# A change to a kernel

A Trainium2 kernel in Tile for eight cores. Each change is traced through the code before it is run; then its result is given, and at the end why.

## The inputs

From the reference program:

~~~python
kernel_name = 'mk_decoder_postln_d1_seqx_r4_14c534'
~~~

The reference program's inputs, by name, type and shape, before any split over the cores:

~~~text
x: bfloat16 [4, 512, 256]
ctx_1024: bfloat16 [4, 512, 256]
L0_attn_Wq: bfloat16 [256, 128]
L0_attn_Wk: bfloat16 [256, 128]
L0_attn_Wg1: bfloat16 [256, 16]
L0_attn_Wg2: bfloat16 [16, 128]
L0_attn_Wv: bfloat16 [256, 256]
L0_attn_Wg: bfloat16 [256, 256]
L0_attn_bg: bfloat16 [256]
L0_attn_Wo: bfloat16 [256, 256]
L0_xattn_W_q: bfloat16 [256, 256]
L0_xattn_W_k: bfloat16 [256, 256]
L0_xattn_W_v: bfloat16 [256, 256]
L0_xattn_W_o: bfloat16 [256, 256]
L0_xattn_b_o: bfloat16 [256]
L0_ffn_W_r: bfloat16 [256, 256]
L0_ffn_W_k: bfloat16 [256, 256]
L0_ffn_W_v: bfloat16 [256, 256]
L0_ffn_mu_r: bfloat16 [256]
L0_ffn_mu_k: bfloat16 [256]
~~~

## The kernel

This version passes the check below.

~~~python
import numpy as np
import concourse.bass as bass
import concourse.tile as tile
from concourse import mybir
from concourse.libnrt import PhysicalAddress, get_dma_mask_from_physical, logical_to_physical_core_id
BF = mybir.dt.bfloat16
F32 = mybir.dt.float32
ACTF = mybir.ActivationFunctionType
ALU = mybir.AluOpType
AX = mybir.AxisListType
GROUPS = [list(range(8))]
def input_shard_spec():
    b = (("core_a", "core_b"), None, None)
    return {"x": b, "ctx_1024": b}
def _consts():
    p = np.arange(128)
    ident = np.eye(128)
    ones = np.ones((128, 128))
    ones128 = np.full((128, 128), 1.0 / 128.0)
    later = (p[:, None] > p[None, :]).astype(np.float64)
    ind = (p[:, None] // 8 == np.arange(16)[None, :]).astype(np.float64)
    bd = (p[:, None] // 8 == np.arange(256)[None, :] // 16).astype(np.float64)
    return np.concatenate([ident, ones, ones128, later, ind, bd], axis=1)
def _np_bf16(a):
    import ml_dtypes
    return np.ascontiguousarray(a).astype(ml_dtypes.bfloat16)
def kernel(tc: tile.TileContext, ins: dict, outs: list) -> None:
    nc = tc.nc
    out = outs[0]
    cst_d = nc.inline_tensor(_np_bf16(_consts()), name="cst_tab")
    qm = (np.arange(128)[:, None] // 16 == np.arange(8)[None, :]).astype(np.float64)
    qmask_d = nc.inline_tensor(_np_bf16(np.repeat(qm[:, :, None], 128, axis=2)), name="qmask_tab")
    core = np.zeros((8, 128, 1))
    core[1::2] = 1.0
    core_d = nc.inline_tensor(core.astype(np.float32), name="core_tab")
    from contextlib import ExitStack
    V, A, G = nc.vector, nc.scalar, nc.gpsimd
    mm = nc.tensor.matmul
    with ExitStack() as es:
        sb = es.enter_context(tc.sbuf_pool(name="sb", bufs=1))
        ps2 = es.enter_context(tc.psum_pool(name="ps2", bufs=2))
        ps = es.enter_context(tc.psum_pool(name="ps", bufs=3))
        psa = es.enter_context(tc.psum_pool(name="psa", bufs=1))
        def S(shape, dt, name):
            return sb.tile(shape, dt, name=name)
        def P2(shape, name, dt=F32):
            return ps2.tile(shape, dt, name=name, tag="big")
        def P1(shape, name, dt=F32):
            return ps.tile(shape, dt, name=name, tag="one")
        def PA(shape, name, dt=F32):
            return psa.tile(shape, dt, name=name, tag="av")
        es.enter_context(tc.manual_schedule())
        todo = []
        def at(t, fn, *a):
            todo.append((t, len(todo), fn, a))
        epsc = S([128, 1], F32, "epsc")
        eps8 = S([128, 1], F32, "eps8")
        c40 = S([128, 1], F32, "c40")
        mhalf = S([128, 1], F32, "mhalf")
        G.memset(mhalf[:], -0.5)
        zero = S([128, 128], BF, "zero")
        wg1 = S([128, 2, 128], BF, "wg1")
        wg2 = S([128, 128], BF, "wg2")
        recv = S([128, 2], BF, "recv")
        every = [S([128, 8, 256], BF, f"every{T}") for T in range(2)]
        V.memset(wg1[:], 0.0)
        V.memset(wg2[:], 0.0)
        V.memset(epsc[:], 1e-5)
        V.memset(eps8[:], 8e-5)
        V.memset(c40[:], 40.0)
        V.memset(zero[:], 0.0)
        V.memset(recv[:], 0.0)
        rows = S([1, 8, 256], BF, "rows")
        x_d, c_d = ins["x"], ins["ctx_1024"]
        cst = S([128, 784], BF, "cst")
        xo = S([128, 2, 256], BF, "xo")
        xp = S([128, 2, 256], BF, "xp")
        ctx = S([128, 4, 256], BF, "ctx")
        flag = S([128, 1], F32, "flag")
        def wload(eng, name, cols, key):
            t = S([128, 2, cols], BF, name)
            eng.dma_start(out=t[:], in_=ins[key][:, :].rearrange("(n p) c -> p n c", p=128))
            return t
        def bload(eng, name, key):
            t = S([128, 256], BF, name)
            eng.dma_start(out=t[:], in_=ins[key][None, :].to_broadcast((128, 256)))
            return t
        wv = wload(nc.scalar, "wv", 256, "L0_attn_Wv")
        nc.scalar.dma_start(out=cst[:, 0:128], in_=cst_d[:, 0:128])
        nc.scalar.dma_start(out=wg1[:, :, 0:16], in_=ins["L0_attn_Wg1"][:, :].rearrange("(n p) c -> p n c", p=128))
        nc.scalar.dma_start(out=wg2[0:16, :], in_=ins["L0_attn_Wg2"][:, :])
        nc.scalar.preload_act_table_set("natural_log_exp_and_others")
        pid = nc.sync.partition_id()
        half = pid % 2
        nc.sync.dma_start(out=xo[:], in_=x_d[0, bass.ds(half * 256, 256), :].rearrange("(n p) c -> p n c", p=128))
        nc.sync.dma_start(out=xp[:], in_=x_d[0, 0:256, :].rearrange("(n p) c -> p n c", p=128))
        wk = wload(nc.sync, "wk", 128, "L0_attn_Wk")
        wq = wload(nc.sync, "wq", 128, "L0_attn_Wq")
        nc.sync.dma_start(out=flag[:], in_=core_d[bass.ds(pid, 1), :, :].rearrange("a p c -> p (a c)"))
        wg = wload(nc.sync, "wg", 256, "L0_attn_Wg")
        bg = bload(nc.sync, "bg", "L0_attn_bg")
        nc.sync.dma_start(out=ctx[:], in_=c_d[0].rearrange("(n p) c -> p n c", p=128))
        xwk = wload(nc.sync, "xwk", 256, "L0_xattn_W_k")
        xwv = wload(nc.sync, "xwv", 256, "L0_xattn_W_v")
        wo = wload(nc.sync, "wo", 256, "L0_attn_Wo")
        xwq = wload(nc.sync, "xwq", 256, "L0_xattn_W_q")
        bo = bload(nc.sync, "bo", "L0_xattn_b_o")
        xwo = wload(nc.sync, "xwo", 256, "L0_xattn_W_o")
        fwr = wload(nc.sync, "fwr", 256, "L0_ffn_W_r")
        fwk = wload(nc.sync, "fwk", 256, "L0_ffn_W_k")
        fwv = wload(nc.sync, "fwv", 256, "L0_ffn_W_v")
        mu = S([128, 2, 2], BF, "mu")
        qmask = S([128, 8, 128], BF, "qmask")
        nc.gpsimd.dma_start(out=cst[:, 128:784], in_=cst_d[:, 128:784])
        with nc.allow_non_contiguous_dma(reason="256 two-byte values each"):
            nc.gpsimd.dma_start(out=mu[:, 0, :], in_=ins["L0_ffn_mu_r"].rearrange("(n p) -> p n", p=128))
            nc.gpsimd.dma_start(out=mu[:, 1, :], in_=ins["L0_ffn_mu_k"].rearrange("(n p) -> p n", p=128))
        nc.gpsimd.dma_start(out=qmask[:], in_=qmask_d[:, :, :])
        ident = cst[:, 0:128]
        ones = cst[:, 128:256]
        ones128 = cst[:, 256:384]
        later = cst[:, 384:512]
        ind = cst[:, 512:528]
        bdm = cst[:, 528:784]
        va = S([128, 4, 16, 17], BF, "va")
        G.memset(va[:, :, :, 16:17], 1.0)
        def transpose(dst, src):
            nc.tensor.transpose(dst, src, ident)
        psum = {}
        def tsl(T):
            return slice(T * 128, (T + 1) * 128)
        def transposes(src, j, name):
            pt = psum[name] = P1([128, 2, 256], name, BF)
            for i in range(2):
                for c in range(2):
                    transpose(pt[:, c, i * 128 : (i + 1) * 128], src[:, j + i, c * 128 : (c + 1) * 128])
        wvc = S([128, 2, 256], BF, "wvc")
        wvm = S([128, 32], F32, "wvm")
        wvr = S([128, 2, 16, 16, 8], BF, "wvr")
        def head_means():
            V.tensor_reduce(wvm[:], wv[:].rearrange("p c (h v) -> p (c h) v", v=16), AX.X, ALU.add)
            V.tensor_scalar(wvm[:], wvm[:], 1.0 / 16.0, None, ALU.mult)
        def centre(c):
            V.tensor_tensor(
                wvc[:, c, :].rearrange("p (h v) -> p h v", v=16),
                wv[:, c, :].rearrange("p (h v) -> p h v", v=16),
                wvm[:, 16 * c : 16 * c + 16].unsqueeze(2).to_broadcast((128, 16, 16)),
                ALU.subtract,
            )
        def replicate(eng, c, b):
            eng.tensor_copy(
                out=wvr[:, c, 8 * b : 8 * b + 8],
                in_=wvc[:, c, :].rearrange("p (h v) -> p v h", v=16)[:, 8 * b : 8 * b + 8, :].unsqueeze(3).to_broadcast((128, 8, 16, 8)),
            )
        wg1T = S([128, 256], BF, "wg1T")
        wgg = S([128, 2, 128], BF, "wgg")
        def g1t():
            p = psum["g1"] = P1([128, 256], "g1p", BF)
            for c in range(2):
                transpose(p[:, c * 128 : (c + 1) * 128], wg1[:, c, :])
        def g12():
            p = psum["g12"] = P1([128, 2, 128], "ggp")
            for c in range(2):
                mm(p[:, c, :], lhsT=wg1T[:, c * 128 : (c + 1) * 128], rhs=wg2[:], start=True, stop=True)
        xoT = S([128, 2, 256], BF, "xoT")
        xpT = S([128, 2, 256], BF, "xpT")
        qkT = S([128, 2, 256], BF, "qkT")
        ga = S([128, 2, 128], F32, "ga")
        lown = S([128, 2, 128], F32, "lown")
        g = S([128, 2, 128], F32, "g")
        gz = S([128, 8, 128], F32, "gz")
        def lanes(name, w_, T):
            p = psum[name, T] = P1([128, 128], name)
            for c in range(2):
                mm(p[:], lhsT=w_[:, c, :], rhs=xoT[:, c, tsl(T)], start=c == 0, stop=c == 1)
        def lcopy(name, i, T):
            A.copy(out=qkT[:, i, tsl(T)], in_=psum[name, T][:])
        def gates_a(T):
            A.activation(ga[:, T, :], psum["kg", T][:], ACTF.Abs)
        def gates_a2(T):
            A.activation(ga[:, T, :], ga[:, T, :], ACTF.Exp, scale=-1.0)
        def gates_b(T):
            A.activation(ga[:, T, :], ga[:, T, :], ACTF.Ln, bias=1.0)
        def gates_c(T):
            V.scalar_tensor_tensor(lown[:, T, :], psum["kg", T][:], 0.0, ga[:, T, :], ALU.min, ALU.subtract)
        def gates_d(T):
            A.activation(g[:, T, :], lown[:, T, :], ACTF.Exp, scale=1.0 / 16.0)
        def gates_rep():
            G.memset(gz[:, :, 0:1], 0.0)
            G.tensor_copy(out=gz[:, :, 1:128], in_=g[:, 1, 1:128].unsqueeze(1).to_broadcast((128, 8, 127)))
        vrs = S([128, 2, 2, 8, 128], BF, "vrs")
        u = S([128, 2, 2, 8, 128], BF, "u")
        st = S([128, 2, 2, 8, 128], BF, "st")
        w = S([128, 2, 2, 8, 128], BF, "w")
        def values(name, T, b, j0=0, n=8):
            vr = psum[name] = P2([128, n, 128], name)
            for j in range(n):
                for c in range(2):
                    mm(vr[:, j, :], lhsT=wvr[:, c, 8 * b + j0 + j].rearrange("p h k -> p (h k)"), rhs=xoT[:, c, tsl(T)], start=c == 0, stop=c == 1)
        def vcopy(name, T, b):
            A.copy(out=vrs[:, T, b], in_=psum[name][:])
        def umul(eng, T, b, j0=0, n=8, name=None):
            src = psum[name][:] if name else vrs[:, T, b, j0 : j0 + n]
            eng.tensor_tensor(u[:, T, b, j0 : j0 + n], src, qkT[:, 0, tsl(T)].unsqueeze(1).to_broadcast((128, n, 128)), ALU.mult)
        def wmul(eng, T, b, j0=0, n=8):
            eng.tensor_tensor(w[:, T, b, j0 : j0 + n], st[:, T, b, j0 : j0 + n], qkT[:, 1, tsl(T)].unsqueeze(1).to_broadcast((128, n, 128)), ALU.mult)
        def scan(T, b, j, n=1):
            V.tensor_tensor_scan(
                st[:, T, b, j : j + n, :].rearrange("p j f -> p (j f)"),
                g[:, T, :] if n == 1 else gz[:, 0:n, :].rearrange("p j f -> p (j f)"),
                u[:, T, b, j : j + n, :].rearrange("p j f -> p (j f)"),
                0.0,
                ALU.mult,
                ALU.add,
            )
        at(2.6, head_means)
        at(3.5, centre, 0)
        at(3.5, g1t)
        at(3.9, lambda: V.tensor_copy(out=wg1T[:], in_=psum["g1"][:]))
        at(4.0, replicate, G, 0, 0)
        at(4.1, centre, 1)
        at(4.3, g12)
        at(4.45, replicate, V, 1, 0)
        at(4.5, transposes, xo, 0, "xoTp")
        at(5.0, lambda: V.tensor_copy(out=wgg[:], in_=psum["g12"][:]))
        at(5.0, replicate, G, 0, 1)
        at(5.1, transposes, xp, 0, "xpTp")
        at(5.15, lambda: A.copy(out=xoT[:, :, 128:256], in_=psum["xoTp"][:, :, 128:256]))
        at(5.4, lambda: V.tensor_copy(out=xoT[:, :, 0:128], in_=psum["xoTp"][:, :, 0:128]))
        at(5.45, lambda: V.tensor_copy(out=xpT[:], in_=psum["xpTp"][:]))
        at(5.6, lanes, "kg", wgg, 1)
        at(5.7, lanes, "k", wk, 1)
        at(5.8, replicate, V, 1, 1)
        at(5.85, values, "vr10a", 1, 0, 0, 4)
        at(5.9, gates_a, 1)
        at(5.9, gates_a2, 1)
        at(6.4, lcopy, "k", 0, 1)
        at(6.5, gates_b, 1)
        at(6.9, gates_c, 1)
        at(7.0, umul, V, 1, 0, 0, 4, "vr10a")
        at(7.1, gates_d, 1)
        at(7.3, values, "vr10b", 1, 0, 4, 4)
        at(7.5, gates_rep)
        at(7.8, scan, 1, 0, 0)
        at(7.8, scan, 1, 0, 1)
        at(7.8, scan, 1, 0, 2)
        at(7.8, scan, 1, 0, 3)
        at(8.9, umul, V, 1, 0, 4, 4, "vr10b")
        at(9.7, scan, 1, 0, 4)
        at(9.7, scan, 1, 0, 5)
        at(9.7, scan, 1, 0, 6)
        at(9.7, scan, 1, 0, 7)
        at(8.2, values, "vr11", 1, 1)
        at(9.1, vcopy, "vr11", 1, 1)
        at(10.0, lanes, "q", wq, 1)
        at(10.6, lcopy, "q", 1, 1)
        at(10.4, umul, G, 1, 1, 4, 4)
        at(11.5, umul, G, 1, 1, 0, 4)
        at(12.8, wmul, G, 1, 0)
        at(14.9, scan, 1, 1, 0, 4)
        at(12.4, scan, 1, 1, 4, 4)
        at(16.0, wmul, V, 1, 1)
        tm = [(1, 0), (1, 1), (0, 0)]
        gt = S([128, 3, 128], F32, "gt")
        ltok = S([128, 3, 128], BF, "ltok")
        vt = S([128, 3, 256], BF, "vt")
        er = S([128, 3, 128], F32, "er")
        kt = S([128, 3, 128], BF, "kt")
        dec = S([128, 2, 128], F32, "dec")
        qd = S([128, 3, 128], BF, "qd")
        bds = S([128, 2, 256], BF, "bds")
        def tokens(name, w_, pool):
            p = psum[name] = pool([128, 3, 128], name)
            for i, (a, n) in enumerate(tm):
                for c in range(2):
                    mm(p[:, i, :], lhsT=(xoT, xpT)[a][:, c, tsl(n)], rhs=w_[:, c, :], start=c == 0, stop=c == 1)
        def tvalues(i):
            a, n = tm[i]
            p = psum["vp%d" % i] = P1([128, 256], "vp")
            for c in range(2):
                mm(p[:], lhsT=(xoT, xpT)[a][:, c, tsl(n)], rhs=wvc[:, c, :], start=c == 0, stop=c == 1)
        def tvcopy(i):
            p = psum["vp%d" % i]
            if tm[i][0]:
                A.activation(vt[:, i, :], p[:], ACTF.Copy, scale=flag[:])
            else:
                A.copy(out=vt[:, i, :], in_=p[:])
        def tgates_a():
            A.activation(gt[:], psum["kt"][:], ACTF.Abs)
        def tgates_a2():
            A.activation(gt[:], gt[:], ACTF.Exp, scale=-1.0)
        def tgates_a3():
            A.activation(gt[:], gt[:], ACTF.Ln, bias=1.0)
        def tgates_b():
            V.scalar_tensor_tensor(ltok[:], psum["kt"][:], 0.0, gt[:], ALU.min, ALU.subtract)
        def suffix():
            rp = psum["rp"] = P1([128, 3, 128], "rp")
            mm(rp[:, 0, :], lhsT=later, rhs=ltok[:, 0, :], start=True, stop=False)
            mm(rp[:, 0, :], lhsT=ones, rhs=ltok[:, 1, :], start=False, stop=True)
            mm(rp[:, 1, :], lhsT=later, rhs=ltok[:, 1, :], start=True, stop=True)
            mm(rp[:, 2, :], lhsT=later, rhs=ltok[:, 2, :], start=True, stop=True)
        def states():
            stp = psum["st"] = P1([128, 2, 256], "stp")
            mm(stp[:, 0, :], lhsT=kt[:, 0, :], rhs=vt[:, 0, :], start=True, stop=False)
            mm(stp[:, 0, :], lhsT=kt[:, 1, :], rhs=vt[:, 1, :], start=False, stop=True)
            mm(stp[:, 1, :], lhsT=kt[:, 2, :], rhs=vt[:, 2, :], start=True, stop=True)
        def decay(T):
            V.tensor_tensor_scan(dec[:, T, :], g[:, T, :], zero[:], 1.0, ALU.mult, ALU.add)
        def qdecay(T):
            G.tensor_tensor(qd[:, T, :], dec[:, T, :], qkT[:, 1, tsl(T)], ALU.mult)
        at(6.9, tokens, "kt", wgg, P1)
        at(7.6, tgates_a)
        at(7.6, tgates_a2)
        at(7.6, tgates_a3)
        at(8.85, tgates_b)
        at(9.2, suffix)
        at(9.6, tokens, "kp", wk, PA)
        at(10.2, lambda: A.activation(er[:], psum["rp"][:], ACTF.Exp, scale=1.0 / 16.0))
        for i in range(3):
            at(10.3 + i * 0.3, tvalues, i)
            at(10.8 + i * 0.4, tvcopy, i)
        at(12.0, lambda: V.tensor_tensor(kt[:], psum["kp"][:], er[:], ALU.mult))
        at(12.2, states)
        at(13.5, lambda: V.tensor_tensor(bds[:], psum["st"][:], bdm.unsqueeze(1).to_broadcast((128, 2, 256)), ALU.mult))
        at(11.3, lanes, "kg", wgg, 0)
        at(11.4, lanes, "k", wk, 0)
        at(11.5, lanes, "q", wq, 0)
        at(11.9, gates_a, 0)
        at(11.9, gates_a2, 0)
        at(12.3, gates_b, 0)
        at(12.35, lcopy, "k", 0, 0)
        at(12.36, lcopy, "q", 1, 0)
        at(12.7, gates_c, 0)
        at(12.8, gates_d, 0)
        at(14.0, decay, 1)
        at(14.1, decay, 0)
        at(14.2, qdecay, 1)
        at(14.25, qdecay, 0)
        at(15.85, lambda: A.activation(qd[:, 2, :], qd[:, 1, :], ACTF.Copy, scale=dec[:, 0, 127:128]))
        at(12.3, values, "vr00", 0, 0)
        at(15.0, vcopy, "vr00", 0, 0)
        at(13.5, values, "vr01", 0, 1)
        at(17.3, vcopy, "vr01", 0, 1)
        at(16.0, umul, G, 0, 0, 0, 4)
        at(17.95, umul, G, 0, 0, 4, 4)
        at(19.0, umul, G, 0, 1, 0, 4)
        at(20.35, umul, G, 0, 1, 4, 4)
        ez = S([128, 2, 256], F32, "ez")
        zc = S([128, 2, 256], F32, "zc")
        gate = S([128, 2, 256], F32, "gate")
        def gate_mm(T):
            zp = psum["z%d" % T] = P1([128, 256], "zp")
            for c in range(2):
                mm(zp[:], lhsT=xoT[:, c, tsl(T)], rhs=wg[:, c, :], start=c == 0, stop=False)
            mm(zp[:], lhsT=ones128, rhs=bg[:], start=False, stop=True)
        def gate_a(T):
            A.activation(zc[:, T, :], psum["z%d" % T][:], ACTF.Relu, bias=c40[:])
        def gate_a2(T):
            A.activation(ez[:, T, :], zc[:, T, :], ACTF.Exp, scale=-1.0, bias=c40[:])
        def gate_b(T):
            A.activation(ez[:, T, :], ez[:, T, :], ACTF.Ln, bias=1.0)
        def gate_b2(T):
            A.activation(ez[:, T, :], ez[:, T, :], ACTF.Exp, scale=-1.0)
        def gate_out(T):
            V.scalar_tensor_tensor(gate[:, T, :], zc[:, T, :], 40.0, ez[:, T, :], ALU.subtract, ALU.mult)
        at(12.2, gate_mm, 1)
        at(12.9, gate_a, 1)
        at(12.9, gate_a2, 1)
        at(16.15, gate_b, 1)
        at(16.15, gate_b2, 1)
        at(16.8, gate_out, 1)
        at(21.6, gate_mm, 0)
        at(22.9, gate_a, 0)
        at(22.9, gate_a2, 0)
        at(24.0, gate_b, 0)
        at(24.0, gate_b2, 0)
        at(25.8, gate_out, 0)
        x2 = S([128, 2, 256], BF, "x2")
        x2T = S([128, 2, 260], BF, "x2T")
        x1s = S([128, 2, 256], BF, "x1s")
        qbds = S([128, 2, 2, 8, 128], BF, "qbds")
        mvs, rss, st6s = {}, {}, {}
        POW = ("t0l1", "t1l2")
        def ln_stats(yp, name, n=128):
            st6 = S([n, 6], F32, name + "6")
            mvs[name] = S([n, 2], F32, name + "mv")
            st6s[name] = st6
            V.bn_stats(out=st6[:], in_=yp)
        def ln_aggr(name):
            V.bn_aggr(out=mvs[name][:], in_=st6s[name][:])
            if name in POW:
                V.tensor_scalar(mvs[name][:, 1:2], mvs[name][:, 1:2], 1e-5, None, ALU.add)
        def ln_rs(name):
            n = mvs[name].shape[0]
            rs = rss[name] = S([n, 1], F32, name + "rs")
            if name in POW:
                G.tensor_tensor(rs[:], mvs[name][:, 1:2], mhalf[0:n], ALU.pow)
                return
            A.activation(rs[:], mvs[name][:, 1:2], ACTF.Ln, bias=epsc[0:n])
        def ln_rs2(name):
            if name not in POW:
                A.activation(rss[name][:], rss[name][:], ACTF.Exp, scale=-0.5)
        def ln_out(yp, name, dst):
            V.tensor_scalar(dst, yp, mvs[name][:, 0:1], rss[name][:], ALU.subtract, ALU.mult)
        def transpose_tile(src, name):
            pt = psum[name] = P1([128, 2, 128], name, BF)
            for c in range(2):
                transpose(pt[:, c, :], src[:, c * 128 : (c + 1) * 128])
        sqs = S([128, 2, 256], F32, "sqs")
        ss = S([128, 2, 16], F32, "ss")
        ogs = S([128, 2, 256], F32, "ogs")
        ogn = S([128, 2, 256], BF, "ogn")
        ogT = S([128, 2, 2, 128], BF, "ogT")
        x1T = S([128, 2, 2, 128], BF, "x1T")
        qs = S([128, 2, 2, 128], BF, "qs")
        def o_mm(T):
            op = psum["o%d" % T] = P1([128, 256], "op")
            opv = op[:].rearrange("p (h v) -> p h v", v=16)
            mm(op[:], lhsT=qd[:, T, :], rhs=bds[:, T, :], start=True, stop=False, skip_group_check=True)
            if T == 1:
                mm(op[:], lhsT=qd[:, 2, :], rhs=bds[:, 0, :], start=False, stop=False, skip_group_check=True)
            for b in range(2):
                for j in range(8):
                    mm(opv[:, :, 8 * b + j], lhsT=w[:, T, b, j, :], rhs=ind, start=False, stop=True, skip_group_check=True)
        def o_sq(T):
            op = psum["o%d" % T]
            A.activation(sqs[:, T, :], op[:], ACTF.Square)
        def o_sum(T):
            V.tensor_reduce(ss[:, T, :], sqs[:, T, :].rearrange("p (h v) -> p h v", v=16), AX.X, ALU.add)
        def o_gate(T):
            V.tensor_tensor(ogs[:, T, :], psum["o%d" % T][:], gate[:, T, :], ALU.mult)
        def o_rs(T):
            A.activation(ss[:, T, :], ss[:, T, :], ACTF.Ln, scale=1.0 / 16.0, bias=eps8[:])
        def o_rs2(T):
            A.activation(ss[:, T, :], ss[:, T, :], ACTF.Exp, scale=-0.5)
        def o_norm(T):
            V.tensor_tensor(
                ogn[:, T, :].rearrange("p (h v) -> p h v", v=16),
                ogs[:, T, :].rearrange("p (h v) -> p h v", v=16),
                ss[:, T, :].unsqueeze(2).to_broadcast((128, 16, 16)),
                ALU.mult,
            )
        def y1_mm(T):
            yp = psum["y1%d" % T] = P1([128, 256], "y1")
            mm(yp[:], lhsT=ident, rhs=xo[:, T, :], start=True, stop=False)
            for c in range(2):
                mm(yp[:], lhsT=ogT[:, T, c, :], rhs=wo[:, c, :], start=False, stop=c == 1)
        def q_mm(T):
            qp = psum["q%d" % T] = P1([128, 2, 128], "qp")
            for d in range(2):
                for c in range(2):
                    mm(qp[:, d, :], lhsT=xwq[:, c, d * 128 : (d + 1) * 128], rhs=x1T[:, T, c, :], start=c == 0, stop=c == 1)
        def q_bd(T, d):
            V.tensor_tensor(qbds[:, T, d], qmask[:], qs[:, T, d, :].unsqueeze(1).to_broadcast((128, 8, 128)), ALU.mult)
        def evac(copy, dst, name):
            copy(out=dst, in_=psum[name][:])
        def y1_stats(T):
            ln_stats(psum["y1%d" % T][:], "t%dl1" % T)
        def y2_stats(T):
            ln_stats(psum["y2%d" % T][:], "t%dl2" % T)
        def y1_aggr(T):
            ln_aggr("t%dl1" % T)
        def y2_aggr(T):
            ln_aggr("t%dl2" % T)
        also = {o_sum: o_gate, o_rs: o_rs2, y1_stats: y1_aggr, y2_stats: y2_aggr, ln_rs: ln_rs2}
        def tail(T, copy, times):
            n = "t%d" % T
            steps = [
                (o_mm, T),
                (o_sq, T),
                (o_sum, T),
                (o_rs, T),
                (o_norm, T),
                (transpose_tile, ogn[:, T, :], n + "og"),
                (evac, copy, ogT[:, T], n + "og"),
                (y1_mm, T),
                (y1_stats, T),
                (ln_rs, n + "l1"),
                (lambda: ln_out(psum["y1%d" % T][:], n + "l1", x1s[:, T, :]),),
                (transpose_tile, x1s[:, T, :], n + "x1"),
                (evac, copy, x1T[:, T], n + "x1"),
                (q_mm, T),
                (evac, copy, qs[:, T], "q%d" % T),
                (q_bd, T, 0),
                (q_bd, T, 1),
            ]
            assert len(steps) == len(times)
            for t, (fn, *a) in zip(times, steps):
                at(t, fn, *a)
                if fn in also:
                    at(t, also[fn], *a)
        tail(1, A.copy, [16.7, 17.0, 17.3, 17.65, 18.0, 18.4, 18.7, 19.0, 19.6, 20.1, 20.4, 21.0, 21.3, 21.6, 22.0, 22.3, 22.9])
        at(17.7, scan, 0, 0, 0)
        at(18.4, scan, 0, 0, 1)
        at(18.4, scan, 0, 0, 2)
        at(18.4, scan, 0, 0, 3)
        at(18.4, scan, 0, 0, 4)
        at(20.1, scan, 0, 0, 5)
        at(20.9, scan, 0, 0, 6)
        at(20.9, scan, 0, 0, 7)
        at(21.5, scan, 0, 1, 0)
        at(21.5, scan, 0, 1, 1)
        at(21.5, wmul, G, 0, 0)
        at(23.5, scan, 0, 1, 2)
        at(23.5, scan, 0, 1, 3)
        at(23.5, scan, 0, 1, 4)
        at(23.5, scan, 0, 1, 5)
        at(23.5, scan, 0, 1, 6)
        at(23.5, scan, 0, 1, 7)
        at(25.6, wmul, V, 0, 1)
        def warm_tile():
            psum["warm"] = PA([128, 512], "warm")
        def warm():
            if "warm" not in psum:
                warm_tile()
            mm(psum["warm"][:], lhsT=ident, rhs=wvr[:, 0, 0:4].rearrange("p a h k -> p (a h k)"), start=True, stop=True, skip_group_check=True)
        for t in (17.1, 17.2, 18.45, 18.5, 19.15, 19.3, 19.35, 21.1, 21.15, 21.4, 21.9, 22.0, 22.05, 22.1):
            at(t, warm)
        ctxT = S([128, 2, 512], BF, "ctxT")
        kcT = S([128, 2, 512], BF, "kcT")
        def kc_mm(d):
            p = psum["kc%d" % d] = P1([128, 512], "kcp")
            for c in range(2):
                mm(p[:], lhsT=xwk[:, c, d * 128 : (d + 1) * 128], rhs=ctxT[:, c, :], start=c == 0, stop=c == 1)
        def vc_mm(k):
            p = psum["vc%d" % k] = P1([128, 256], "vcp")
            for c in range(2):
                mm(p[:], lhsT=ctxT[:, c, k * 128 : (k + 1) * 128], rhs=xwv[:, c, :], start=c == 0, stop=c == 1)
        def vc_copy(k):
            A.copy(out=va[:, k, :, 0:16], in_=psum["vc%d" % k][:].rearrange("p (h v) -> p h v", v=16))
        for i, j in enumerate((0, 2)):
            at(14.6 + i * 0.1, transposes, ctx, j, "ctxTp%d" % i)
            at((18.2, 18.95)[i], lambda j=j, i=i: A.copy(out=ctxT[:, :, j * 128 : (j + 2) * 128], in_=psum["ctxTp%d" % i][:]))
        for d in range(2):
            at((19.45, 20.15)[d], kc_mm, d)
            at((20.1, 20.6)[d], lambda d=d: A.copy(out=kcT[:, d, :], in_=psum["kc%d" % d][:]))
        for k in range(4):
            at((20.8, 21.7, 22.1, 22.5)[k], vc_mm, k)
            at((21.5, 22.3, 22.55, 22.8)[k], vc_copy, k)
        muf = S([128, 2, 2], F32, "muf")
        omu = S([128, 2, 2], F32, "omu")
        wmix = S([128, 2, 2, 2, 256], BF, "wmix")
        wvT = S([128, 2, 256], BF, "wvT")
        fT = S([128, 2, 2, 256], BF, "fT")
        def mu_prep():
            G.tensor_copy(out=muf[:], in_=mu[:])
            G.tensor_scalar(omu[:], muf[:], -1.0, 1.0, ALU.mult, ALU.add)
        def f_tr(i, wf):
            pt = psum["f%d" % i] = P1([128, 2, 256], "fwt", BF)
            for d in range(2):
                for c in range(2):
                    transpose(pt[:, c, d * 128 : (d + 1) * 128], wf[:, d, c * 128 : (c + 1) * 128])
        def f_scale(i, j):
            for c in range(2):
                V.tensor_scalar(wmix[:, i, j, c, :], fT[:, i, c, :], (muf, omu)[j][:, i, c : c + 1], None, ALU.mult)
        at(24.0, mu_prep)
        for i, wf in ((0, fwr), (1, fwk), (2, fwv)):
            t = (35.6, 36.4, 40.0)[i]
            at(t, f_tr, i, wf)
            at(t + 0.3, evac, V.tensor_copy, fT[:, i] if i < 2 else wvT[:], "f%d" % i)
            if i < 2:
                at(t + 0.7, f_scale, i, 0)
                at(t + 0.7, f_scale, i, 1)
        units = [(T, d, k) for T in (1, 0) for d in range(2) for k in range(4)]
        pts = {}
        def scores(n):
            T, d, k = units[n]
            scp = psum["s%d" % n] = P2([128, 8, 128], "scp")
            for hh in range(2):
                mm(scp[:, 4 * hh : 4 * hh + 4, :], lhsT=kcT[:, d, k * 128 : (k + 1) * 128], rhs=qbds[:, T, d, 4 * hh : 4 * hh + 4, :], start=True, stop=True)
        def expo(n):
            pts[n] = sb.tile([128, 8, 128], BF, name="pt", tag="pt", bufs=6)
            A.activation(pts[n][:], psum["s%d" % n][:], ACTF.Exp, scale=0.25)
        def av(n):
            T, d, k = units[n]
            if d + k == 0:
                psum["av%d" % T] = PA([128, 16, 17], "av")
            for h in range(8):
                mm(psum["av%d" % T][:, 8 * d + h, :], lhsT=pts[n][:, h, :], rhs=va[:, k, 8 * d + h, :], start=d + k + h == 0, stop=k == 3, skip_group_check=True)
        E1, E0 = 23.9, 33.0
        for n in range(16):
            t = E1 + 0.95 * n if n < 8 else E0 + 0.95 * (n - 8)
            at(t, expo, n)
            at(t - (1.2 if n < 2 else 0.9), scores, n)
            at(t + 0.95 if n < 8 else max(t + 0.95, 36.7 + 0.01 * n), av, n)
        tail(0, V.tensor_copy, [26.4, 26.65, 26.9, 27.6, 27.9, 28.3, 28.5, 28.7, 29.1, 29.6, 29.9, 30.4, 30.6, 30.9, 31.2, 31.5, 32.1])
        mbd = S([128, 2, 8, 16], BF, "mbd")
        pq = S([128, 2, 512], BF, "pq")
        nmax = S([128, 1], BF, "nmax")
        safe_f = S([1, 1], F32, "safe_f")
        safe = S([1, 1], mybir.dt.int32, "safe")
        reg = {}
        def m_mm():
            p = psum["m"] = P1([128, 2, 8, 16], "mq")
            for d in range(2):
                for c in range(2):
                    blk = xwq[:, c, d * 128 : (d + 1) * 128]
                    mm(p[:, d].rearrange("p h v -> p (h v)"), lhsT=blk, rhs=blk, start=c == 0, stop=c == 1)
        def m_mask():
            V.tensor_tensor(mbd[:], psum["m"][:], qmask[:, :, 0:16].unsqueeze(1).to_broadcast((128, 2, 8, 16)), ALU.mult)
        def kn_mm(d):
            p = psum["kn%d" % d] = P1([128, 512], "kn")
            mm(p[:], lhsT=mbd[:, d].rearrange("p h v -> p (h v)"), rhs=kcT[:, d, :], start=True, stop=True)
        def kn_mul(d):
            V.tensor_tensor(pq[:, d, :], psum["kn%d" % d][:], kcT[:, d, :], ALU.mult)
        def kn_sum():
            p = psum["n2"] = P1([128, 4, 2, 8], "n2")
            for k in range(4):
                for d in range(2):
                    mm(p[:, k, d, :], lhsT=pq[:, d, k * 128 : (k + 1) * 128], rhs=qmask[:, :, 0], start=True, stop=True)
        def kn_max():
            V.tensor_reduce(nmax[:], psum["n2"][:].rearrange("p k d h -> p (k d h)"), AX.X, ALU.max)
        def kn_t():
            p = psum["nt"] = P1([1, 128], "nt")
            mm(p[:], lhsT=nmax[:], rhs=ident, start=True, stop=True)
        def kn_cmp():
            V.tensor_reduce(safe_f[:], psum["nt"][:], AX.X, ALU.max)
        def kn_cmp2():
            V.tensor_scalar(safe[:], safe_f[:], 324.0, None, ALU.is_le)
        ENG = (mybir.EngineType.PE, mybir.EngineType.Activation, mybir.EngineType.DVE)
        def kn_load():
            reg["safe"] = nc.values_load(safe[0:1, 0:1], engines=ENG, min_val=0, max_val=1, skip_runtime_bounds_check_because="a comparison's result")
        at(27.4, m_mm)
        at(28.05, m_mask)
        at(32.0, kn_mm, 0)
        at(32.7, kn_mul, 0)
        at(32.9, kn_mm, 1)
        at(33.4, kn_mul, 1)
        at(34.0, kn_sum)
        at(34.3, kn_max)
        at(34.6, kn_t)
        at(34.8, kn_cmp)
        at(34.8, kn_cmp2)
        at(35.2, kn_load)
        negm = S([128, 128], BF, "negm")
        negmT = S([128, 128], BF, "negmT")
        mrow = S([128, 16], F32, "mrow")
        mbk = S([128, 2, 8, 128], BF, "mbk")
        def exact(T):
            pool = P1 if T else P2
            for d in range(2):
                for h in range(8):
                    p = pool([128, 512], "qk")
                    mm(p[:], lhsT=qbds[:, T, d, h, :], rhs=kcT[:, d, :], start=True, stop=True)
                    V.tensor_reduce(mrow[:, 8 * d + h : 8 * d + h + 1], p[:], AX.X, ALU.max)
            V.memset(negm[:], 0.0)
            V.tensor_scalar(negm[:, 0:16], mrow[:], -1.0, None, ALU.mult)
            p = pool([128, 128], "nm", BF)
            transpose(p[:], negm[:])
            V.tensor_copy(out=negmT[:], in_=p[:])
            for d in range(2):
                V.tensor_tensor(
                    mbk[:, d],
                    negmT[:].unsqueeze(1).to_broadcast((128, 8, 128)),
                    ident[:, 8 * d : 8 * d + 8].unsqueeze(2).to_broadcast((128, 8, 128)),
                    ALU.mult,
                )
            for d in range(2):
                for k in range(4):
                    for hh in range(2):
                        p = pool([128, 4, 128], "sx")
                        mm(p[:], lhsT=kcT[:, d, k * 128 : (k + 1) * 128], rhs=qbds[:, T, d, 4 * hh : 4 * hh + 4, :], start=True, stop=False)
                        mm(p[:], lhsT=ones, rhs=mbk[:, d, 4 * hh : 4 * hh + 4, :], start=False, stop=True)
                        pt = sb.tile([128, 4, 128], BF, name="px", tag="px", bufs=2)
                        A.activation(pt[:], p[:], ACTF.Exp, scale=0.25)
                        for h in range(4):
                            hd = 8 * d + 4 * hh + h
                            mm(psum["av%d" % T][:, hd, :], lhsT=pt[:, h, :], rhs=va[:, k, hd, :], start=d + k + hh + h == 0, stop=k == 3, skip_group_check=True)
        def guard(T):
            with tc.If(reg["safe"] == 0, preferred_fallthrough_block=False):
                exact(T)
        at(36.2, guard, 1)
        at(E0 + 0.95 * 8 + 0.25, guard, 0)
        at_ = S([128, 2, 256], BF, "at")
        atT = S([128, 2, 2, 128], BF, "atT")
        rc = S([128, 2, 16], F32, "rc")
        def a_norm(T):
            avp = psum["av%d" % T]
            V.reciprocal(rc[:, T, :], avp[:, :, 16])
            V.tensor_tensor(at_[:, T, :].rearrange("p (h v) -> p h v", v=16), avp[:, :, 0:16], rc[:, T, :].unsqueeze(2).to_broadcast((128, 16, 16)), ALU.mult)
        def y2_a(T):
            y2 = psum["y2%d" % T] = P1([128, 256], "y2")
            mm(y2[:], lhsT=ident, rhs=x1s[:, T, :], start=True, stop=False)
            mm(y2[:], lhsT=ones128, rhs=bo[:], start=False, stop=False)
        def y2_b(T):
            for c in range(2):
                mm(psum["y2%d" % T][:], lhsT=atT[:, T, c, :], rhs=xwo[:, c, :], start=False, stop=c == 1)
        def finish(T, times):
            n = "t%d" % T
            steps = [
                (a_norm, T),
                (transpose_tile, at_[:, T, :], n + "at"),
                (evac, V.tensor_copy, atT[:, T], n + "at"),
                (y2_a, T),
                (y2_b, T),
                (y2_stats, T),
                (ln_rs, n + "l2"),
                (lambda: ln_out(psum["y2%d" % T][:], n + "l2", x2[:, T, :]),),
                (transpose_tile, x2[:, T, :], n + "x2"),
                (evac, V.tensor_copy, x2T[:, :, 1 + T * 128 : 129 + T * 128], n + "x2"),
            ]
            assert len(steps) == len(times)
            for t, (fn, *a) in zip(times, steps):
                at(t, fn, *a)
                if fn in also:
                    at(t, also[fn], *a)
        finish(1, [36.3, 37.0, 37.3, 37.4, 37.7, 38.2, 38.7, 39.0, 39.6, 39.8])
        E = E0 + 0.95 * 8
        finish(0, [E + 0.5, E + 1.2, E + 1.5, E - 0.4, E + 1.7, E + 2.3, E + 3.0, E + 3.4, E + 4.0, E + 4.3])
        x3 = [S([128, 256], BF, f"x3{T}") for T in range(2)]
        x3row = S([1, 256], BF, "x3row")
        er_ = S([128, 2, 256], F32, "er_")
        kr = S([128, 2, 256], BF, "kr")
        ka = S([128, 2, 256], BF, "ka")
        y3T = S([128, 2, 256], BF, "y3T")
        G.memset(y3T[:, :, 128:129], 0.0)
        toks = (slice(0, 129), slice(129, 256))
        def f_tiles(T):
            if T:
                p = P1([128, 508], "frk")
                psum["r1"], psum["k1"] = (p[:, i * 254 : i * 254 + 254].rearrange("p (d f) -> p d f", d=2) for i in range(2))
            else:
                psum["r0"], psum["k0"] = P2([128, 2, 129], "fr")[:], P2([128, 2, 129], "fk")[:]
        def f_mm(T, w_, d):
            if w_ and d == 0:
                f_tiles(T)
            p = psum["rk"[w_] + "%d" % T]
            for i in range(2):
                for c in range(2):
                    x_ = x2T[:, c, slice(toks[T].start + 1 - i, toks[T].stop + 1 - i)]
                    mm(p[:, d, :], lhsT=wmix[:, w_, i, c, d * 128 : (d + 1) * 128], rhs=x_, start=d + i + c == 0 and w_ * T == 0, stop=i + c == 2, skip_group_check=True)
        def f_relu(T):
            A.activation(kr[:, :, toks[T]], psum["k%d" % T], ACTF.Relu)
        def f_square(T):
            V.tensor_tensor(ka[:, :, toks[T]], kr[:, :, toks[T]], kr[:, :, toks[T]], ALU.mult)
        def sig_a(T):
            A.activation(er_[:, :, toks[T]], psum["r%d" % T], ACTF.Exp, scale=-1.0)
        def sig_b(T):
            V.tensor_scalar(er_[:, :, toks[T]], er_[:, :, toks[T]], 1e18, 1.0, ALU.min, ALU.add)
        def sig_c(T):
            A.activation(er_[:, :, toks[T]], er_[:, :, toks[T]], ACTF.Ln)
        def sig_d(T):
            A.activation(er_[:, :, toks[T]], er_[:, :, toks[T]], ACTF.Exp, scale=-1.0)
        def o3_mm(T):
            n = toks[T].stop - toks[T].start
            fp = psum["fo%d" % T] = P1([128, 2, n], "fo")
            for d in range(2):
                for c in range(2):
                    mm(fp[:, d, :], lhsT=wvT[:, c, d * 128 : (d + 1) * 128], rhs=ka[:, c, toks[T]], start=d + c == 0, stop=c == 1, skip_group_check=True)
        def y3_mul(T):
            V.tensor_tensor(y3T[:, :, toks[T]], psum["fo%d" % T][:], er_[:, :, toks[T]], ALU.mult)
        LN3 = {1: (128, 1, 128), 0: (128, 0, 0), 2: (1, 1, 128)}
        def y3_a(L):
            n, T, _ = LN3[L]
            yp = psum["y3%d" % L] = P1([n, 256], "y3")
            mm(yp[:], lhsT=ident[:, 0:n], rhs=x2[:, T, :], start=True, stop=False, skip_group_check=True)
        def y3_b(L):
            n, _, t0 = LN3[L]
            for c in range(2):
                mm(psum["y3%d" % L][:, c * 128 : (c + 1) * 128], lhsT=y3T[:, c, t0 : t0 + n], rhs=ident, start=False, stop=True, skip_group_check=True)
        def y3_stats(L):
            ln_stats(psum["y3%d" % L][:], "l3%d" % L, LN3[L][0])
        def y3_out(L):
            ln_out(psum["y3%d" % L][:], "l3%d" % L, x3row[:] if L == 2 else x3[L][:])
        F1, F = 44.0, E + 4.6
        for T, t in ((1, F1), (0, F)):
            for w_ in (1, 0):
                for d in range(2):
                    at(t + 0.1, f_mm, T, w_, d)
            at(t + 0.7, f_relu, T)
            at(t + 0.8, sig_a, T)
            at(t + 1.0, f_square, T)
            at(t + 1.2, sig_b, T)
            at(t + 1.3, o3_mm, T)
            at(t + 1.6, sig_c, T)
            at(t + 1.9, sig_d, T)
            at(t + 2.1, y3_mul, T)
        for L, t in ((1, F1), (0, F), (2, F + 0.2)):
            at(t + 1.9, y3_a, L)
            at(t + 2.4, y3_b, L)
            at(t + 2.7, y3_stats, L)
            at(t + 3.05, ln_aggr, "l3%d" % L)
            at(t + 3.1, ln_rs, "l3%d" % L)
            at(t + 3.15, ln_rs2, "l3%d" % L)
            at(t + 3.6, y3_out, L)
        at(F - 0.5, lambda: V.tensor_copy(out=x2T[:, :, 0], in_=recv[:]))
        lastc = S([128, 2], BF, "lastc")
        def phys(arm, r):
            return logical_to_physical_core_id(arm.logical - arm.logical % 8 + r, arm.node_id_4)
        def send(arm, to, dst, src, sem):
            me = phys(arm, arm.logical % 8)
            pa = PhysicalAddress.from_phys(phys(arm, to), node_id=arm.node_id_4)
            cc.remote_dma(dst, src, remote_sem=sem, pid=pa.pnc, routing_id=pa.rid, dma_engine_mask=get_dma_mask_from_physical(me, phys(arm, to)))
        def incs(arm, senders, to):
            return sum(get_dma_mask_from_physical(phys(arm, r), phys(arm, to)).bit_count() for r in senders)
        ov = out[:, :, :].rearrange("b (h t p) c -> t p (b h) c", h=2, p=128)
        def exchange_last():
            G.tensor_copy(out=lastc[:], in_=x2T[:, :, 256])
            for arm in tc.SwitchCoreId([mybir.EngineType.Pool]):
                r = arm.logical % 8
                if r % 2 == 0:
                    send(arm, r + 1, recv[:], lastc[:], cc.sems[0])
                else:
                    cc.wait_inc(cc.sems[0], incs(arm, [r - 1], r), acquire=[recv[:]])
        def gather(T):
            for arm in tc.SwitchCoreId([mybir.EngineType.Pool, mybir.EngineType.SP]):
                r = arm.logical % 8
                if r:
                    send(arm, 0, every[T][:, r, :], x3[T][:], cc.sems[1 + T])
                    if T == 0:
                        send(arm, 0, rows[:, r, :], x3row[:], cc.sems[3])
                else:
                    nc.sync.dma_start(out=ov[T, :, 0, :], in_=x3[T][:])
                    if T == 0:
                        nc.sync.dma_start(out=ov[1, 0:1, 0, :], in_=x3row[:])
                    cc.wait_inc(cc.sems[1 + T], incs(arm, range(1, 8), 0), acquire=[every[T][:]])
                    nc.sync.dma_start(out=ov[T, :, 1:8, :], in_=every[T][:, 1:8, :])
                    if T == 0:
                        cc.wait_inc(cc.sems[3], incs(arm, range(1, 8), 0), acquire=[rows[:]])
                        nc.sync.dma_start(out=ov[1, 0:1, 1:8, :], in_=rows[:, 1:8, :])
        at(40.1, exchange_last)
        at(F1 + 3.9, gather, 1)
        at(F + 4.2, gather, 0)
        cc = es.enter_context(tc.collective(replica_groups=GROUPS, shared_outs=[recv[:], every[0][:], every[1][:], rows[:]], sems=4))
        for t, i, fn, a in sorted(todo, key=lambda e: e[:2]):
            fn(*a)
~~~

## The check

Each version is built for the chip and then run in the instruction-level simulator with its race detector on. The run must end, and the outputs must be finite and agree with the reference within bounds. A version can fail by a data race, a semaphore race, a deadlock, NaN or inf, wrong values, a read of memory that it has not written, or a refusal by the build. The simulator fills memory that was never written with NaN and refuses most reads of bytes that still belong to an earlier tile. Tile gives a tile its slot at its first write; tiles of one tag take their slots in the order in which the code first writes them, while other ready work may be reordered; a deadlock over slots is found when the kernel is built.

## Change 1, to the kernel above

~~~diff
--- before.py
+++ after.py
@@ -728,7 +728,7 @@
             for i in range(2):
                 for c in range(2):
                     x_ = x2T[:, c, slice(toks[T].start + 1 - i, toks[T].stop + 1 - i)]
-                    mm(p[:, d, :], lhsT=wmix[:, w_, i, c, d * 128 : (d + 1) * 128], rhs=x_, start=d + i + c == 0 and w_ * T == 0, stop=i + c == 2, skip_group_check=True)
+                    mm(p[:, d, :], lhsT=wmix[:, w_, i, c, d * 128 : (d + 1) * 128], rhs=x_, start=i + c == 0, stop=i + c == 2, skip_group_check=True)
         def f_relu(T):
             A.activation(kr[:, :, toks[T]], psum["k%d" % T], ACTF.Relu)
         def f_square(T):
@@ -746,7 +746,7 @@
             fp = psum["fo%d" % T] = P1([128, 2, n], "fo")
             for d in range(2):
                 for c in range(2):
-                    mm(fp[:, d, :], lhsT=wvT[:, c, d * 128 : (d + 1) * 128], rhs=ka[:, c, toks[T]], start=d + c == 0, stop=c == 1, skip_group_check=True)
+                    mm(fp[:, d, :], lhsT=wvT[:, c, d * 128 : (d + 1) * 128], rhs=ka[:, c, toks[T]], start=c == 0, stop=c == 1, skip_group_check=True)
         def y3_mul(T):
             V.tensor_tensor(y3T[:, :, toks[T]], psum["fo%d" % T][:], er_[:, :, toks[T]], ALU.mult)
         LN3 = {1: (128, 1, 128), 0: (128, 0, 0), 2: (1, 1, 128)}
@@ -822,5 +822,26 @@
         at(F1 + 3.9, gather, 1)
         at(F + 4.2, gather, 0)
         cc = es.enter_context(tc.collective(replica_groups=GROUPS, shared_outs=[recv[:], every[0][:], every[1][:], rows[:]], sems=4))
-        for t, i, fn, a in sorted(todo, key=lambda e: e[:2]):
+        order = [
+            0, 1, 2, 3, 4, 5, 6, 7, 8, 9, 10, 11, 12, 13, 14, 15, 16, 17, 18, 19, 20, 21, 22, 23, 47, 24, 25,
+            26, 27, 48, 49, 50, 240, 270, 28, 37, 29, 32, 168, 30, 38, 64, 31, 39, 53, 33, 79, 51, 41, 67, 34,
+            40, 52, 68, 35, 36, 55, 69, 54, 81, 42, 45, 56, 80, 57, 59, 43, 44, 58, 60, 87, 82, 61, 65, 72,
+            74, 88, 138, 62, 73, 76, 46, 89, 70, 66, 75, 139, 90, 83, 93, 63, 78, 91, 140, 141, 99, 92, 71,
+            84, 94, 100, 102, 152, 154, 101, 153, 248, 103, 120, 85, 142, 121, 155, 143, 122, 144, 104, 123,
+            95, 156, 105, 86, 124, 96, 158, 128, 157, 77, 145, 106, 125, 97, 107, 129, 146, 126, 159, 147,
+            108, 131, 127, 148, 109, 130, 160, 132, 149, 110, 150, 161, 111, 133, 162, 134, 112, 151, 113,
+            163, 135, 164, 114, 136, 115, 137, 116, 165, 117, 98, 166, 227, 118, 167, 228, 173, 230, 229, 180,
+            231, 183, 119, 232, 179, 233, 169, 249, 234, 182, 174, 235, 186, 236, 170, 185, 176, 189, 237,
+            188, 250, 238, 239, 192, 251, 191, 252, 241, 195, 253, 242, 194, 198, 243, 175, 244, 201, 172,
+            245, 254, 255, 181, 197, 184, 246, 187, 190, 193, 256, 196, 177, 200, 247, 204, 257, 258, 259,
+            171, 207, 203, 178, 206, 199, 202, 210, 209, 213, 212, 216, 215, 219, 260, 262, 222, 218, 263,
+            265, 264, 225, 266, 267, 205, 221, 208, 211, 214, 217, 220, 268, 224, 269, 223, 271, 226, 261,
+            274, 272, 273, 275, 332, 277, 276, 286, 278, 279, 288, 289, 280, 281, 287, 282, 283, 291, 290,
+            284, 293, 292, 331, 295, 285, 294, 296, 298, 297, 300, 301, 299, 303, 302, 305, 310, 311, 307,
+            304, 306, 308, 312, 317, 313, 309, 314, 315, 324, 318, 316, 325, 319, 333, 326, 320, 327, 321,
+            328, 322, 329, 323, 330, 334,
+        ]
+        assert sorted(order) == list(range(len(todo)))
+        for i in order:
+            _, _, fn, a = todo[i]
             fn(*a)
~~~

### Trace

1. The hunks.
- `f_mm`: `start` goes from `d + i + c == 0 and w_ * T == 0` to `i + c == 0`. It touches `frk` (tag "one") for T=1 and `fr`/`fk` (tag "big") for T=0.
- `o3_mm`: `start` goes from `d + c == 0` to `c == 0`. It touches `fo` (tag "one").
- Final loop: the sort by time becomes an explicit `order` over `todo`. It touches the trace order of every instruction, hence tags "one" (3 slots), "big" (2), "av" (1) and "pt" (6), and the collective calls.

2. `f_mm` flags. `frk` is `[128, 508]` fp32, 2032 bytes, one bank: r1 in columns 0-253, k1 in 254-507. One call issues four matmuls for one (w_, d), i,c = 00, 01, 10, 11, with start on the first only. Does a start damage a neighbour? The Trainium skill's PSUM page says `first_mm` clears written-bits over the bank, not data, and that interleaved open groups lose sums. Each call finishes its group before the next starts, and matmuls complete in program order. Closed: finished columns keep their data.

3. The new order matters here: 286, 288, 289, 287 is k d0, r d0, r d1, k d1. `f_tiles` runs `if w_ and d == 0`, which is 286, so both views exist. Every group now starts itself, so k d1 after r's starts is right. T=0 runs 298, 300, 301, 299, the same shape in separate tiles. In `o3_mm` each d is a two-matmul group run in sequence; closed likewise.

4. Count of `todo`. Marks by hand: `tokens kt` 47, `values vr00` 79, `tail(1)` 99-119, scans and wmuls of T=0 120-137, warm 138-151, ctx/kc/vc 152-167, `mu_prep` 168, f 169-178, units 179+3n (expo), 180+3n (scores), 181+3n (av) to 226, `tail(0)` 227-247, m/kn 248-259, guards 260-261, finishes 262-285, F 286-309, LN3 310-330, 331-334. That is 335 entries, and the largest index, 334, fits the assertion.

5. 240 and 270 run very early. Are they reads before writing? They are `ln_rs2("t0l1")` and `ln_rs2("t1l2")`. Both names are in `POW`, so `if name not in POW` does nothing. Closed.

6. First part, writers before readers. 0-23 keep code order. 47 follows 9 and 12-14. 24 precedes 28; 25 precedes 27; 32 precedes 33; 38 precedes 41 and 42, which precede 45 and 44. 51 precedes 52, 52 precedes 54, 54 precedes 61. 55-60 and 61 precede 62, then 63. 73 precedes 75; 74 precedes 76; 75 and 76 precede 78. `o_mm(1)` at 99 needs 43, 46, 63, 76, 78, all earlier. 92 precedes 102.

7. Tag "one", early. Sequence: kt, kg0 (64), q1 (39), rp (52), vp0 (55), vp1, vp2, z1 (87), k0 (65), stp (62), q0 (66), z0 (93), o1 (99), ctx 152 and 154, m (248). At 55, kg0 lives until `gates_c` 72 and rp until 54, but q1 was released by 40: one slot is free. At 59: kg0, vp1, vp2, exactly three. At 65: kg0, z1, k0. At 62 kg0 is gone (72). At 93: stp, q0, z0. At 99 stp is gone (63). Each new tile has a release before it in the trace.

8. The m tile is held from 248 to `m_mask` 249, across many allocations. Would a strict rotation strand og1 (106) on m's slot? The language takes slots from a free pool. The passing order confirms it: z0 is live until 22.9 while vc2 (22.1) must be written for the ACT copy at 22.55, before z0's release on the same ACT queue; rotation would cycle there. So two slots remain. At 106 kc0 was released by 157 and kc1 is live: fits. At 108, 107 and 159 are done. At 160, 162: m, y1, vc. At 114, 113 has released y1 and vc2 is live. At 116, 115 is done. At 227: m, vc3, o0. At 173: m, o0, f1. At 169 o0 is released by 228 and 230, so m, f1, f0 fill all three; 249 comes before 234. Closed.

9. Middle, tag "one": y1_0 (236) lives to 241 while kn0 (250) is freed by 251 before kn1 (252); 242, 244, 254, 256, 177 each follow a release. `ctxT` 153 and 155 precede 156; `kcT` 157 and 159 precede 180; `qbds` 118 precedes 180 and 246 precedes 204.

10. Tags "big" and "pt". scores n+2 always follows expo n: 186 after 179, 189 after 182, 201 after 194, 222 after 215, 225 after 218. With six "pt" slots, expo 0-5 come first; expo6 (197) follows av0 (181). Before guard 1, exponentials 8-12 are live; expo13 (218) makes six; expo14 (221) follows av8 (205); expo15 (224) follows more avs. No cycle.

11. Tag "av": kp is last read at 61, before the first warm 138. Warm ends at 151, before 181. av1 ends at guard 260 and `a_norm` 262, before av8 at 205. Units run in rising n, so the bank's only start, at n=0 or n=8, comes first.

12. Guards. At 260 the released list is 178, 255, 257, 243, 245, 241: all three "one" slots are free for `exact(1)`, and the live scores13 is in "big". At 261, 224 has freed both "big" slots and 226 has ended av0. `kn_load` 259 precedes both.

13. Ending. f_mm T=1 needs x2T columns 129-256 (273) and `wmix` (171, 172, 175, 176): earlier. T=0 needs 331 and 285, before 298. 332 follows 273; the only later Pool work is 333 and 334. Column 128 of `y3T` is the memset zero at 311 and is rewritten at 309, after; that row of x3 is replaced by `x3row`. Slots at 324: y31, y30, y32, since 309 released fo0. 316 precedes 333; 323 and 330 precede 334.

14. Weighing. The riskiest accesses are og1 at 106 with m still held, which closes on 157 before 106, and k d1 (287) after the starts of r, which closes on `start=i + c == 0`. No fault was met, so the forecast is that the check is passed; the remaining doubt is a miscounted index in the permutation.

Verdict before the run: it passes the check (chance of passing: 93 in 100).

### Result

The version passed the check.

## Why change 1 passed

A near version deadlocked:

~~~text
concourse.bass_interp.DeadlockException: Deadlock detected!
Tile pt_1014 (needed by I-1015, InstActivation from kernel.py::573) is waiting for a slot of tag 'pt' (without tag= or offset=, a tile's tag is its name) of pool 'sb' (bufs=6); all of that tag's slots are held by pt_1004, pt_429, pt_440, pt_454, pt_469, pt_484.
Tile scp_1034 (needed by I-1035, InstMatmult from kernel.py::570) is waiting for a slot of tag 'big' of pool 'ps2' (bufs=2); all of that tag's slots are held by scp_1008, scp_1016.
If the tiles on a line above must be live at the same time, raise bufs= for their tag or give some of them another tag.
[cut]
~~~

From that version to this one (the hunks that bear on the fault; 2 others are left out):

~~~diff
--- before.py
+++ after.py
@@ -825,20 +825,20 @@
         order = [
             0, 1, 2, 3, 4, 5, 6, 7, 8, 9, 10, 11, 12, 13, 14, 15, 16, 17, 18, 19, 20, 21, 22, 23, 47, 24, 25,
-            26, 27, 48, 49, 50, 240, 270, 331, 28, 74, 114, 242, 79, 29, 168, 243, 30, 115, 32, 116, 244, 80,
-            31, 81, 33, 245, 117, 34, 118, 64, 65, 37, 82, 246, 119, 67, 138, 70, 180, 68, 83, 38, 247, 108,
-            139, 35, 179, 183, 109, 84, 36, 140, 182, 110, 141, 51, 186, 85, 69, 236, 185, 189, 72, 237, 272,
-            41, 238, 188, 142, 192, 273, 239, 263, 73, 143, 45, 191, 195, 332, 144, 194, 120, 145, 198, 121,
-            241, 146, 197, 201, 122, 75, 286, 123, 200, 287, 264, 204, 124, 86, 125, 111, 126, 207, 112, 203,
-            113, 42, 127, 265, 206, 210, 128, 129, 284, 266, 209, 131, 285, 288, 267, 55, 132, 213, 56, 268,
-            289, 133, 212, 269, 57, 44, 216, 58, 147, 219, 290, 271, 215, 59, 292, 152, 134, 148, 60, 149,
-            135, 153, 222, 136, 218, 154, 87, 155, 150, 151, 88, 93, 291, 62, 89, 293, 294, 94, 63, 90, 225,
-            95, 221, 169, 162, 170, 53, 163, 156, 171, 96, 310, 91, 172, 311, 157, 312, 97, 164, 92, 295, 165,
-            313, 98, 314, 160, 224, 161, 298, 315, 296, 299, 316, 300, 297, 333, 302, 166, 304, 66, 39, 301,
-            167, 71, 306, 40, 130, 137, 303, 256, 158, 257, 305, 99, 258, 159, 46, 259, 100, 227, 102, 307,
-            43, 101, 173, 228, 230, 103, 174, 308, 250, 229, 104, 52, 175, 231, 54, 251, 76, 232, 252, 176,
-            248, 77, 78, 253, 61, 177, 309, 181, 184, 187, 190, 105, 193, 196, 199, 202, 260, 262, 106, 107,
-            233, 205, 208, 211, 214, 249, 217, 220, 223, 226, 178, 234, 261, 274, 275, 277, 278, 235, 279,
-            254, 276, 280, 255, 281, 282, 283, 317, 324, 318, 325, 319, 326, 320, 327, 321, 328, 322, 329,
-            323, 330, 334,
+            26, 27, 48, 49, 50, 240, 270, 28, 37, 29, 32, 168, 30, 38, 64, 31, 39, 53, 33, 79, 51, 41, 67, 34,
+            40, 52, 68, 35, 36, 55, 69, 54, 81, 42, 45, 56, 80, 57, 59, 43, 44, 58, 60, 87, 82, 61, 65, 72,
+            74, 88, 138, 62, 73, 76, 46, 89, 70, 66, 75, 139, 90, 83, 93, 63, 78, 91, 140, 141, 99, 92, 71,
+            84, 94, 100, 102, 152, 154, 101, 153, 248, 103, 120, 85, 142, 121, 155, 143, 122, 144, 104, 123,
+            95, 156, 105, 86, 124, 96, 158, 128, 157, 77, 145, 106, 125, 97, 107, 129, 146, 126, 159, 147,
+            108, 131, 127, 148, 109, 130, 160, 132, 149, 110, 150, 161, 111, 133, 162, 134, 112, 151, 113,
+            163, 135, 164, 114, 136, 115, 137, 116, 165, 117, 98, 166, 227, 118, 167, 228, 173, 230, 229, 180,
+            231, 183, 119, 232, 179, 233, 169, 249, 234, 182, 174, 235, 186, 236, 170, 185, 176, 189, 237,
+            188, 250, 238, 239, 192, 251, 191, 252, 241, 195, 253, 242, 194, 198, 243, 175, 244, 201, 172,
+            245, 254, 255, 181, 197, 184, 246, 187, 190, 193, 256, 196, 177, 200, 247, 204, 257, 258, 259,
+            171, 207, 203, 178, 206, 199, 202, 210, 209, 213, 212, 216, 215, 219, 260, 262, 222, 218, 263,
+            265, 264, 225, 266, 267, 205, 221, 208, 211, 214, 217, 220, 268, 224, 269, 223, 271, 226, 261,
+            274, 272, 273, 275, 332, 277, 276, 286, 278, 279, 288, 289, 280, 281, 287, 282, 283, 291, 290,
+            284, 293, 292, 331, 295, 285, 294, 296, 298, 297, 300, 301, 299, 303, 302, 305, 310, 311, 307,
+            304, 306, 308, 312, 317, 313, 309, 314, 315, 324, 318, 316, 325, 319, 333, 326, 320, 327, 321,
+            328, 322, 329, 323, 330, 334,
         ]
         assert sorted(order) == list(range(len(todo)))
~~~

The change could most easily have broken at tag "pt". `expo` takes a slot from `bufs=6`, and a slot is freed only after `av` of the same unit has read it. The seventh exponential (entry 197) therefore cannot run until the first `av` (entry 181) has, and under `tc.manual_schedule()` 181 must not stand on PE behind scores8 (entry 204), which waits for that exponential. The new `order` has "255, 181, 197", so the first six (179, 182, 185, 188, 191, 194) fill the tag and 181 then frees one. Later, 218 makes six live again, and 205 stands before 221.

The near version lists 197, and all sixteen exponentials, before 181. Its message fits: `pt_1014` waits while six `pt` tiles hold every slot. `scp_1034` then waits on tag 'big', because an exponential that cannot run does not release its score tile. Likely `pt_1014` is entry 197 and `scp_1034` entry 204; the message names only lines of `expo` and `scores`.

The deciding rule is the slot count `bufs=6`, with tiles of one tag first written in code order and each engine's order fixed by `tc.manual_schedule()`: the `av` that frees a slot must not stand on PE behind `scores` that wait for the blocked exponential. It comes from the code, the check's text and the message.

The `start` hunks have no part in that deadlock. With `start=i + c == 0` in `f_mm` and `start=c == 0` in `o3_mm`, each matmul group begins itself, and each finishes before the next in its bank begins.

On a chip. No chip run of this version is shown, and a pass in the simulator leaves that open.

The trace in hindsight. The forecast was right. Step 10 decided it: "expo6 (197) follows av0 (181)" is the point on which the near version failed. Step 14 ranked og1 at 106 and k d1 (287) as riskiest instead, though both of those accounts also hold.

Step 11 is false in "the bank's only start, at n=0 or n=8": `exact` has another, `start=d + k + hh + h == 0`, in the same tile under the guard. It restarts the whole sum there, so nothing breaks.

Recounted and right: 335 entries, the three-slot counts at 59, 65, 93 and 324, and six exponentials at 218. Step 8 rested on free-pool allocation rather than rotation; the pass agrees with it. The pass also settles the doubt about a miscounted index.

To carry over. When a kernel's trace order is replaced by an explicit permutation, count for each tag how many tiles are written before the first reader that frees one, and where they exceed the tag's slots, see that this reader does not stand on its engine behind work that waits for the blocked write; here the first `av` had to stand on PE ahead of scores8, which waits for the seventh `expo`, because "pt" has six slots.
